# A change to a kernel

A Trainium2 kernel in raw Bass. Each change is traced through the code before it is run; then its result is given, and at the end why.

## The inputs

From the reference program:

~~~python
kernel_name = 'mk_gnn_preln_d4_gnn_r8_49b0ad'
~~~

The reference program's inputs, by name, type and shape:

~~~text
x: float32 [6250, 128]
src: int32 [206250]
dst: int32 [206250]
edge_attr_3: float32 [206250, 3]
edge_weight: float32 [206250]
L0_gnn_W: float32 [128, 128]
L0_gnn_attn_l: float32 [4, 32]
L0_gnn_attn_r: float32 [4, 32]
L0_gnn_bias: float32 [128]
L0_gnn_Wo: float32 [128, 128]
L0_gnn_bo: float32 [128]
L0_gnn_gamma: float32 [128]
L0_gnn_beta: float32 [128]
L1_gnn_weight: float32 [128, 128]
L1_gnn_lin1_w: float32 [128, 128]
L1_gnn_lin1_b: float32 [128]
L1_gnn_lin2_w: float32 [128, 128]
L1_gnn_lin2_b: float32 [128]
L2_gnn_W_up0: float32 [32, 32]
L2_gnn_W_up1: float32 [32, 32]
L2_gnn_mlp_w0: float32 [8, 64]
L2_gnn_mlp_b0: float32 [64]
L2_gnn_mlp_w1: float32 [64, 64]
L2_gnn_mlp_b1: float32 [64]
L2_gnn_mlp_w2: float32 [64, 128]
L2_gnn_mlp_b2: float32 [128]
L2_gnn_W_out0: float32 [64, 32]
L2_gnn_W_out1: float32 [64, 32]
L3_gnn_W: float32 [128, 128]
L3_gnn_bias: float32 [128]
L3_gnn_ln_gamma: float32 [128]
L3_gnn_ln_beta: float32 [128]
~~~

## The kernel

This version passes the check below. Parts that the changes do not touch are left out, as marked.

~~~python
import concourse.bass as bass
from concourse import mybir
from contextlib import ExitStack
import numpy as np
F32, BF16, I32 = mybir.dt.float32, mybir.dt.bfloat16, mybir.dt.int32
ALU = mybir.AluOpType
ACT = mybir.ActivationFunctionType
AX = mybir.AxisListType.X
P = 128
N = 6250
E = 206250
C = 128
H, F = 4, 32
NB = 8
HID = 64
TN = (N + P - 1) // P
NPAD = (TN + 1) * P
TG = 7
U = 4
B0 = 32
PIECE = 8
T = 51 * B0
GROUPS = T // U
EDGE_GROUPS = -(-E // (P * U))
LOOP = -(-E // (P * U * 2))
BATCHES = -(-E // (P * B0))
W0 = 2 * H + C
W1 = C + 1
COPIES = U
# ... lines 30 to 33 left out
TP = 102
# ... lines 35 to 50 left out
        self.eng, self.sem, self.done, self.step, self.per = eng, sem, 0, None, 0
    def loop(self, step, per):
        self.step, self.per, self.n = step, per, 0
# ... lines 54 to 56 left out
        self.step = None
# ... lines 58 to 65 left out
def wait_over(eng, sem, value):
    if not isinstance(value, int) or value > 0:
        eng.wait_ge(sem, value)
def ring(eng, total, slots, step):
    with eng.Fori(0, total // slots) as g:
        for r in range(slots):
            step(slots * g + r, g, r)
    for n in range(total - total % slots, total):
        step(n, n // slots, n % slots)
def peeled_ring(eng, total, slots, step):
    for n in range(slots):
        step(n, 0, n)
    with eng.Fori(1, total // slots) as g:
        for r in range(slots):
# ... lines 80 to 85 stand in the diff
    ctx = ExitStack()
    def dram(name, shape, dt=F32):
        return nc.dram_tensor(name, shape, dt, kind="Internal").ap()
    table0 = dram("table0", [NPAD, W0])
    limbs0 = dram("limbs0", [NPAD, 3 * H], BF16)
    table1 = dram("table1", [NPAD, W1])
    table2 = dram("table2", [NPAD, C])
    table3 = dram("table3", [NPAD, C])
# ... lines 94 to 98 left out
    basis = dram("basis", [GROUPS * 2 * NB, 2 * P])
    used_sems = []
    with ctx:
# ... lines 102 to 108 left out
        def alloc(stack):
            def sb(name, shape, dt=F32):
                return stack.enter_context(nc.sbuf_tensor(name, shape, dt))
            def ps(name, shape, dt=F32):
                return stack.enter_context(nc.psum_tensor(name, shape, dt))
            def one_sem(name):
                used_sems.append(stack.enter_context(nc.semaphore(name)))
                return used_sems[-1]
            def sem(name, n=None):
                return one_sem(name) if n is None else [one_sem(f"{name}{i}") for i in range(n)]
            return sb, ps, sem
        sb, _, _ = alloc(ctx)
        def pool_sems(name, n):
# ... lines 122 to 128 stand in the diff
        ACC = sb("ACC", [P, 2, NPAD])
        SRC = sb("SRC", [P, T])
        REL = sb("REL", [P, T])
        DINV = sb("DINV", [P, TN])
        RSTD = sb("RSTD", [P, TN])
        D0 = sb("D0", [1, T], I32)
        ident = K[:, CI:CJ]
        lane = K[:, CJ:CT]
        def nodes(table, width):
            return table[0:TN * P, :].rearrange("(t p) c -> p t c", p=P)[:, :, 0:width]
        def one_hots(dst, n, numbers=lane):
            return nc.vector.tensor_tensor(
                dst, numbers.unsqueeze(1).to_broadcast([P, dst.shape[1], P]),
                REL[:, bass.ds(n * dst.shape[1], dst.shape[1])].unsqueeze(2).to_broadcast([P, dst.shape[1], P]),
                ALU.is_equal)
        def windows(eng, tile):
            _, firsts = nc.values_load_multi_w_load_instructions(
                D0[0:1, bass.ds(tile, U)], engines=(eng.engine,), min_val=0, max_val=N,
                skip_runtime_bounds_check_because="a dst is a node number, and padding edges end at N")
            return firsts
        def flat(ap):
            return ap.rearrange("t e -> (t e)").rearrange("(p k) -> p k", p=P)
        def node_stage(L, width, table, load, n_load, prepare, ones=0, extra=None, scale=None, clear=False, limbs=None):
            with ExitStack() as st:
                sb, ps, sem = alloc(st)
                hn = HN[:, 0:TN * C].rearrange("p (t c) -> p t c", t=TN)
                TAB = sb(f"TAB{L}", [P, TN, width + ones])
                sq = TAB[:, :, 0:C]
                WT = sb(f"WT{L}", [P, width])
                WX = sb(f"WX{L}", [P, 2 * C])
# ... lines 159 to 164 left out
                s_w, s_chain, s_var, s_sqrt, s_rows, s_t, s_ht, s_prod, s_tab, s_done, s_ones, s_out = (sem(f"{n}_{L}") for n in (
# ... lines 166 to 171 left out
                with nc.Block() as block:
                    @block.sync
                    def _(sp):
# ... lines 175 to 177 left out
                        sp.wait_ge(s_w, 16 * n_load)
                        sp.wait_ge(s_done, steps)
# ... lines 180 to 187 left out
                        sp.wait_ge(s_out, 32 if limbs is None else 64)
                    @block.vector
                    def _(dve):
# ... lines 191 to 193 left out
                        dve.wait_ge(s_w, 16 * n_load)
# ... lines 195 to 239 left out
                    def _(pe):
                        with pe.Fori(0, steps) as g:
                            pe.wait_ge(s_rows, g + 1)
                            for i in range(TG):
                                last = nc.tensor.transpose(psT[:, i, :], turn[:, i, :], ident)
                            last.then_inc(s_t, 1)
                            pe.wait_ge(s_ht, g + 1)
                            for i in range(TG):
                                if extra is None:
                                    last = nc.tensor.matmul(psM[:, i, 0:width], turned[:, i, :], WT[:, :], start=True, stop=True)
                                else:
                                    nc.tensor.matmul(psM[:, i, 0:C], turned[:, i, :], WT[:, :], start=True, stop=True)
                                    nc.tensor.matmul(psM[:, i, C:2 * C], turned[:, i, :], WX[:, 0:C], start=True, stop=True)
                                    last = nc.tensor.matmul(psT[:, i, :], turned[:, i, :], WX[:, C:2 * C], start=True, stop=True)
                            last.then_inc(s_prod, 1)
                            pe.wait_ge(s_done, g + 1)
        def join(L, table, TAB, WT, load, prepare, update, project=None, first=None, pool=None, act_first=None, hn=None, turned=None, scale=None):
            steps, half = TN // TG, 4
            width = TAB.shape[2]
            with ExitStack() as st:
                sb, ps, sem = alloc(st)
# ... lines 261 to 267 left out
                s_chain, s_tiny, s_hn, s_sq, s_std, s_t, s_turned, s_prod, s_done, s_ones, s_out = (sem(f"{n}_j{L}") for n in (
                    "s_chain", "s_tiny", "s_hn", "s_sq", "s_std", "s_t", "s_turned", "s_prod", "s_done", "s_ones", "s_out"))
                def tiles(g):
# ... lines 271 to 276 left out
                with nc.Block() as block:
# ... lines 278 to 320 left out
                    def _(act):
# ... lines 322 to 324 left out
                        for g in range(steps):
# ... lines 326 to 328 left out
                            for i in range(TG):
                                at = g * TG + i
                                last = nc.scalar.activation(junk[:, i, :], centred(g)[:, i, :], ACT.Square, accum_out=RSTD[:, at:at + 1])
# ... lines 332 to 335 left out
                            own = turnedR[:, g % 2, :] if turned is None else turned[:, g * TG * P:(g + 1) * TG * P]
# ... lines 337 to 377 left out
        def prepare0(link, WT, WX):
            for i in range(2):
                part = WX[:, i * C:(i + 1) * C]
# ... lines 381 to 383 left out
        with staged:
            sb, ps, sem = alloc(staged)
            TT = T // TP
# ... lines 387 to 391 left out
            with ExitStack() as st:
                sb, ps, sem = alloc(st)
# ... lines 394 to 402 left out
                s_const, s_in, s_x, s_pad, s_float, s_chain, s_none, s_edge, s_ends, s_rel, s_rowm, s_marks = (sem(n + "_m") for n in (
                    "s_const", "s_in", "s_x", "s_pad", "s_float", "s_chain", "s_none", "s_edge", "s_ends", "s_rel", "s_rowm", "s_marks"))
                half = TN // 2
                with nc.Block() as block:
                    @block.sync
                    def _(sp):
                        sp.dma_start(edge_i[:, :, :], a["dst_rows"].rearrange("(p t) e -> p t e", p=TP)).then_inc(s_edge, 16)
                        sp.dma_start(X[:, 0:half, :], a["x"][0:half * P, :].rearrange("(t p) c -> p t c", p=P)).then_inc(s_x, 16)
                        first, last = a["dst_first"], a["dst_last"]
# ... lines 412 to 536 left out
                    def load(n, g, r):
                        sp.wait_ge(s_batch, n + 1)
                        sp.dma_start(index[:, r, :], a["src_batches"][bass.ds(n, 1), :, :].rearrange("b p t -> (b p) t")).then_inc(s_index[r], 16)
                        for h in range(H):
                            sp.dma_start(marks[h * B0:(h + 1) * B0, r, :], edge_marks[bass.ds(n * B0, B0), :]).then_inc(s_marks[r], 16)
                        sp.dma_start(rowm[:, r, :], tile_marks[bass.ds(n, 1), :]).then_inc(s_rowm[r], 16)
                        for q in range(pieces):
                            for k in range(q * PIECE, (q + 1) * PIECE):
                                if k % U == 0:
                                    firsts = windows(sp, n * B0 + k)
                                sp.dma_start(er[:, r, k, :], limbs0[bass.ds(firsts[k % U], P), :]).then_inc(s_erw[r], 16)
                        for q in range(pieces):
                            wait_over(sp, s_hotT, (n - 1) * pieces + (q + 1))
                            sp.dma_start(relB[q], rel_f[bass.ds(n * B0 + q * PIECE, PIECE), :].rearrange("t e -> (t e)").unsqueeze(0).to_broadcast([P, PIECE * P])).then_inc(s_rel[q], 16)
# ... lines 551 to 582 left out
                    def step(n, g, r):
                        for q in range(pieces):
                            act.wait_ge(s_rel[q], 16 * n + 16)
                            wait_over(act, s_turned, n * pieces + (q - 1))
                            own = hotT[:, q % 2, :, :].rearrange("p t e -> p (t e)")
                            nc.scalar.activation(relB[q], relB[q], ACT.Abs, bias=K[:, CN:CN + 1]).then_inc(s_abs, 1)
                            act.wait_ge(s_abs, n * pieces + (q + 1))
                            nc.scalar.activation(own, relB[q], ACT.Relu, bias=K[:, C1:C1 + 1], scale=-1.0).then_inc(s_hotT, 1)
                        act.wait_ge(s_peak, n + 1)
                        nc.scalar.activation(decay[:, :], decay[:, :], ACT.Exp).then_inc(s_decay, 1)
                        act.wait_ge(s_shift, n + 1)
                        nc.scalar.activation(weight[:, :], weight[:, :], ACT.Exp).then_inc(s_exp, 1)
# ... lines 595 to 682 left out
                    def add(n, s, first, end):
                        for k in range(first, end):
                            if k % U == 0:
                                add.firsts = windows(dve, n * B0 + k)
                            at = add.firsts[k % U]
                            if k == 0:
                                node = ACC[:, 0, bass.ds(at, 1)]
                                link(nc.vector.tensor_scalar(node, node, fadeC[:, s:s + 1], None, ALU.mult))
                            dve.wait_ge(s_sum, n * B0 + (k + 1))
                            own = ACC[:, 0, bass.ds(at, P)]
                            nc.vector.tensor_tensor(own, own, psA[:, k % 4, 0:P], ALU.add).then_inc(s_free, 1)
                            dve.wait_ge(s_free, n * B0 + (k + 5))
                        if end == B0:
                            dve.sem_inc(s_batch, 1)
                    def step(n, g, r, s, tiles=B0):
                        chunk(n + 1, g if r < R - 1 else g + 1, (r + 1) % R, 1 - s, lambda first, end: add(n, s, first, end), tiles)
# ... lines 699 to 750 left out
                    def sums(n, r, s, first, end):
                        for k in range(first, end):
                            if k % (B0 // 4) == 0:
                                pe.wait_ge(s_msg, 4 * n + (1 + k // (B0 // 4)))
                            pe.wait_ge(s_free, n * B0 + (k + 1))
                            nc.tensor.matmul(psA[:, k % 4, 0:P], rows[:, r, k, 0:C], hots[s][:, k, :], start=True, stop=True).then_inc(s_sum, 1)
                    def step(n, g, r, s):
                        chunk(n + 1, g if r < R - 1 else g + 1, (r + 1) % R, 1 - s, lambda first, end: sums(n, r, s, first, end))
# ... lines 759 to 767 left out
        with spanning:
            sb, ps, sem = alloc(spanning)
            unit = sb("unit", [P, T, 3])
            LIN = ACC[:, 1, 0:TN * C].rearrange("p (t c) -> p t c", t=TN)
            second = ExitStack()
            with second:
# ... lines 774 to 777 left out
                with ExitStack() as st:
                    sb, ps, sem = alloc(st)
                    TAB = sb("TAB1", [P, TN, W1])
                    WT = sb("WT1", [P, C])
# ... lines 782 to 892 left out
                with ExitStack() as st:
# ... lines 894 to 907 left out
                    WX = sb("WX1", [P, 2 * C])
                    tileT = sb("tileT1", [P, P])
                    bias = sb("bias1", [P, 2, C])
# ... lines 911 to 918 left out
                    numbers, below = psK[:, 0, :], psK[:, 1, :]
# ... lines 920 to 930 left out
                    with nc.Block() as block:
                        @block.sync
                        def _(sp):
# ... lines 934 to 937 left out
                            def load(n, g, r):
                                sp.wait_ge(s_done, n + 1)
                                sp.dma_start(srow[:, r, :, :].rearrange("p u e -> p (u e)"), src_f[bass.ds(n * U, U), :].rearrange("t e -> (t e)").unsqueeze(0).to_broadcast([P, U * P])).then_inc(s_srow[r], 16)
                                firsts = windows(sp, n * U)
                                for u in range(U):
                                    sp.dma_start(win[:, r, u, :], table1[bass.ds(firsts[u], P), :]).then_inc(s_win[r], 16)
                                if r == R - 1:
                                    sp.wait_ge(s_basis, g + 1)
                                    sp.dma_start(basis[bass.ds(g * RB, RB), :], radius[:, :]).then_inc(s_stored, 16)
                                    sp.wait_ge(s_stored, 16 * g + 16)
                                    lengths(g + 1)
# ... lines 949 to 961 left out
                        def _(dve):
# ... lines 963 to 974 left out
                            def lengths3(g):
                                own = unit[:, bass.ds(g * piece, piece), :]
                                link(nc.vector.tensor_tensor(square[:, :, :], own, own, ALU.mult))
                                nc.vector.reduce_sum(length[:, :], square[:, :, :], axis=AX).then_inc(s_long, 1)
                            def directions(g):
                                own = unit[:, bass.ds(g * piece, piece), :]
# ... lines 981 to 984 left out
                            def step(n, g, r, linears=False, pieces=False):
# ... lines 986 to 1003 left out
                                for u in range(U):
                                    last = nc.vector.tensor_scalar(hotW[:, s, u, :], lane, REL[:, bass.ds(n * U + u, 1)],
# ... lines 1006 to 1048 left out
                            def step(n, g, r, linears=False, pieces=False):
                                    s = r % 2
                                    if r == 0:
                                        act.wait_ge(s_clip, g + 1)
                                        nc.scalar.activation(radius[:, :], radius[:, :], ACT.Square, bias=K[0:RB, CR:CR + 1],
                                                             scale=float(NB - 1)).then_inc(s_square, 1)
                                        act.wait_ge(s_square, g + 1)
                                        nc.scalar.activation(radius[:, :], radius[:, :], ACT.Exp, scale=-0.5).then_inc(s_exp, 1)
                                    if r == 0 and linears:
                                        wait_over(act, s_lin, g)
                                        nc.scalar.copy(tileT[:, :], HN[:, bass.ds(g * P, P)]).then_inc(s_tile, 1)
                                    if r == 2 and pieces:
                                        act.wait_ge(s_long, g + 1)
                                        nc.scalar.activation(length[:, :], length[:, :], ACT.Sqrt).then_inc(s_unit, 1)
                                    act.wait_ge(s_mix, n + 1)
                                    nc.scalar.copy(mix[:, s, :, :], psX[:, :, :]).then_inc(s_mixed, 1)
                                    act.wait_ge(s_rows, n + 1)
                                    for u in range(U):
                                        wait_over(act, s_added[u], 16 * n - 16)
                                    nc.scalar.copy(sums[:, s, :, :], psV[:, s, :, 0:W1]).then_inc(s_done, 1)
# ... lines 1069 to 1083 left out
                        def _(pe):
                            def step(n, g, r, linears=False):
# ... lines 1086 to 1094 left out
                                    for u in range(U):
                                        last = nc.tensor.matmul(psX[:, u, :], hotW[:, s, u, :], same[:, s, u, :], start=True, stop=True)
                                    pe.wait_ge(s_node, n + 1)
                                    for u in range(U):
                                        last = nc.tensor.matmul(psD[:, 0:TN], hotB[:, s, u, :], hotA[:, s, u, :], start=False, stop=False, skip_group_check=True)
# ... lines 1100 to 1103 left out
                                    for u in range(U):
                                        last = nc.tensor.matmul(psV[:, s, u, 0:W1], mix[:, s, u, :], win[:, r, u, :], start=True, stop=True)
# ... lines 1106 to 1117 left out
                        def _(pool):
                            def step(n, g, r):
                                    s = r % 2
                                    pool.wait_ge(s_index, n + 1)
                                    pool.wait_ge(s_done, n + (R + 1))
                                    for u in range(U):
                                        wait_over(pool, s_added[u], 16 * n)
                                        pool.nop(nofuse=True)
                                        nc.gpsimd.indirect_dma_start(
                                            out=sums1[u][:, :], in_=sums[:, s, u, :], in_offset=None, compute_op=ALU.add,
                                            out_offset=bass.IndirectOffsetOnAxis(ap=index[:, s, u:u + 1], axis=0)).then_inc(s_added[u], 16)
                            pool.wait_ge(s_clear, 16 * COPIES)
                            peeled_ring(pool, EDGE_GROUPS, R, step)
                            for u in range(U):
                                pool.wait_ge(s_added[u], 16 * EDGE_GROUPS)
            third = ExitStack()
            with third:
                sb, ps, sem = alloc(third)
                w0 = sb("w0_2", [2 * NB, P])
                w1 = sb("w1_2", [P, P])
                w2 = sb("w2_2", [P, 2, P])
                b01 = sb("b01_2", [P, 2])
                b2 = sb("b2_2", [P, P])
                with ExitStack() as st:
                    sb, ps, sem = alloc(st)
                    TAB = HN[:, 0:TN * C].rearrange("p (t c) -> p t c", t=TN)
                    WT = sb("WT2", [P, C])
                    WX = sb("WX2", [P, C])
                    slots = 3
                    part = sb("part1", [P, slots, COPIES, TG, W1])
                    s_set, s_in, s_pair, s_used, s_zero = (sem(n + "_f1") for n in ("s_set", "s_in", "s_pair", "s_used", "s_zero"))
                    s_part = sem("s_part_f1", slots)
                    def load2(sp):
                        def parts(g):
                            if g >= slots:
                                sp.wait_ge(s_used, g - slots + 1)
                            for k in range(COPIES):
                                sp.dma_start(part[:, g % slots, k, :, :], sums1[k][g * TG * P:(g + 1) * TG * P, :].rearrange("(t p) c -> p t c", p=P)).then_inc(s_part[g % slots], 16)
                        parts(0)
                        sp.wait_ge(s_set, 1)
                        sp.dma_start(WX[0:F, 0:F], a["L2_gnn_W_up0"]).then_inc(s_in, 16)
                        for c in range(3):
                            sp.dma_start(WX[F + c:C:3, F * (c + 1):F * (c + 2)], a["L2_gnn_W_up1"]).then_inc(s_in, 16)
                        for i in range(2):
                            half = slice(i * HID, (i + 1) * HID)
                            sp.dma_start(w0[i * NB:(i + 1) * NB, half], a["L2_gnn_mlp_w0"]).then_inc(s_in, 16)
                            sp.dma_start(w1[half, half], a["L2_gnn_mlp_w1"]).then_inc(s_in, 16)
                            sp.dma_start(w2[half, i, :], a["L2_gnn_mlp_w2"]).then_inc(s_in, 16)
                            sp.dma_start(b01[half, 0:1], a["L2_gnn_mlp_b0"].unsqueeze(1)).then_inc(s_in, 16)
                            sp.dma_start(b01[half, 1:2], a["L2_gnn_mlp_b1"].unsqueeze(1)).then_inc(s_in, 16)
                        sp.dma_start(b2[:, :], a["L2_gnn_mlp_b2"].unsqueeze(0).to_broadcast([P, P])).then_inc(s_in, 16)
                        for g in range(1, TN // TG):
                            parts(g)
                    def prepare2(link):
# ... lines 1172 to 1174 left out
                        nc.vector.memset(w2[:, :, :], 0.0).then_inc(s_set, 1)
                        nc.vector.wait_ge(s_in, 16 * 15)
                        link(nc.vector.tensor_scalar(WT[:, :], WX[:, :], float(F ** -0.5), None, ALU.mult))
                    def update2(link, g):
                        at = slice(g * TG, (g + 1) * TG)
                        one, two, three_, four = (part[:, g % slots, k, :, :] for k in range(COPIES))
                        nc.vector.wait_ge(s_part[g % slots], 16 * COPIES * (g // slots + 1))
# ... lines 1182 to 1184 left out
                        nc.vector.tensor_tensor(X[:, at, :], X[:, at, :], one[:, :, 0:C], ALU.add)
                        link(nc.vector.tensor_tensor(LIN[:, at, :], LIN[:, at, :], one[:, :, C:W1].to_broadcast([P, TG, C]), ALU.mult))
                        nc.vector.tensor_tensor(X[:, at, :], X[:, at, :], LIN[:, at, :], ALU.add).then_inc(s_used, 1)
                        nc.vector.wait_ge(s_used, g + 1)
                    def zeros2(pool):
                        nc.gpsimd.memset(ACC[:, 0, :], 0.0)
                        for g in range(TN // TG):
                            pool.wait_ge(s_used, g + 1)
                            end = (g + 1) * TG * P if g + 1 < TN // TG else NPAD
                            nc.gpsimd.memset(ACC[:, 1, g * TG * P:end], 0.0)
                    join(2, table2, TAB, WT, load2, prepare2, update2, pool=zeros2)
# ... lines 1196 to 1215 stand in the diff
                    s_index, s_base = sem("s_index_e2"), sem("s_base_e2", R)
                    with nc.Block() as block:
# ... lines 1218 to 1234 stand in the diff
                                    nc.gpsimd.indirect_dma_start(
                                        out=rows[:, n % R, u, :], out_offset=None, in_=table2[:, :],
                                        in_offset=bass.IndirectOffsetOnAxis(ap=index[:, at:at + 1], axis=0)).then_inc(s_rows[n % R], 16)
                            for r in range(R):
# ... lines 1239 to 1276 stand in the diff
                                dve.wait_ge(s_dot, 2 * n + 1)
                                nc.vector.tensor_tensor(dot[:, :, 0, :], dot[:, :, 0, :], dot[:, :, 1, :], ALU.add).then_inc(s_dot, 1)
                                dve.wait_ge(s_q1, n + 1)
                                nc.vector.tensor_tensor(m1, q1[:, :, :].unsqueeze(2).to_broadcast([P, U, 3, F]), along, ALU.mult)
                                add(before, firsts, 1)
                                dve.wait_ge(s_dot, 2 * n + 2)
                                nc.vector.tensor_tensor(dot[:, :, 1, :], dot[:, :, 0, :], dot[:, :, 2, :], ALU.add).then_inc(s_dot3, 1)
                                nc.vector.tensor_tensor(m2, weights[2].unsqueeze(2).to_broadcast([P, U, 3, F]), vectors, ALU.mult)
                                add(before, firsts, 2)
                                nc.vector.tensor_tensor(mid[:, s, :, 0:F], weights[0], scalars, ALU.mult)
# ... lines 1287 to 1335 stand in the diff
            own = sb("own3", [P, TN, C])
            rowsB = sb("rowsB3", [P, 3, C])
            with ExitStack() as st:
                sb, ps, sem = alloc(st)
                WA = sb("WA2", [P, 2, C])
                WT = sb("WT3", [P, C])
                wst = sb("wst2", [P, 2, F])
                psU = ps("psU2", [P, 2, 8 * C])
                s_in, s_ready, s_proj, s_added = (sem(n + "_f2") for n in ("s_in", "s_ready", "s_proj", "s_added"))
                def load_out(sp):
                    sp.dma_start(wst[0:2 * F, 0, :], a["L2_gnn_W_out0"]).then_inc(s_in, 16)
                    for part in range(2):
                        for c in range(3):
                            block, at = divmod(2 + 3 * part + c, 4)
                            sp.dma_start(wst[at * F:(at + 1) * F, block, :], a["L2_gnn_W_out1"][part * F:(part + 1) * F, :]).then_inc(s_in, 16)
                    sp.dma_start(WT[:, :], a["L3_gnn_W"]).then_inc(s_in, 16)
                def prepare_out(link):
# ... lines 1353 to 1356 left out
                    for part in range(2):
                        for c in range(3):
                            block, at = divmod(2 + 3 * part + c, 4)
                            rows = slice(at * F, (at + 1) * F)
# ... lines 1361 to 1365 left out
                def project_out(pe, g):
                    if g > 1:
                        pe.wait_ge(s_added, g - 1)
                    for i in range(TG):
                        cols = slice((g * TG + i) * P, (g * TG + i + 1) * P)
                        nc.tensor.matmul(psU[:, g % 2, i * C:(i + 1) * C], ACC[:, 0, cols], WA[:, 0, :], start=True, stop=False)
                        done = nc.tensor.matmul(psU[:, g % 2, i * C:(i + 1) * C], ACC[:, 1, cols], WA[:, 1, :], start=False, stop=True)
                    done.then_inc(s_proj, 1)
                def update_out(link, g):
                    at = slice(g * TG, (g + 1) * TG)
                    nc.vector.wait_ge(s_proj, g + 1)
                    nc.vector.tensor_tensor(X[:, at, :], X[:, at, :], psU[:, g % 2, 0:TG * C].rearrange("p (t c) -> p t c", t=TG), ALU.add).then_inc(s_added, 1)
                    nc.vector.wait_ge(s_added, g + 1)
                join(3, table3, own[:, :, :], WT, load_out, prepare_out, update_out, project=project_out, first=first_out,
                     hn=HN[:, 0:TN * C].rearrange("p (t c) -> p t c", t=TN), scale=DINV)
# ... lines 1381 to 1394 stand in the diff
                hn = HN[:, 0:TN * C].rearrange("p (t c) -> p t c", t=TN)
                with nc.Block() as block:
                    @block.sync
                    def _(sp):
                        sp.dma_start(index[:, :], a["src_cols"]).then_inc(s_index, 16)
                        for i, name in enumerate(("bias", "ln_gamma", "ln_beta")):
                            sp.dma_start(rowsB[:, i, :], a["L3_gnn_" + name].unsqueeze(0).to_broadcast([P, C])).then_inc(s_rowsB, 16)
                        sp.wait_ge(s_index, 16)
                    @block.gpsimd
# ... lines 1404 to 1410 stand in the diff
                                nc.gpsimd.indirect_dma_start(
                                    out=rows[:, n % R, u, :], out_offset=None, in_=table3[:, :],
                                    in_offset=bass.IndirectOffsetOnAxis(ap=index[:, at:at + 1], axis=0)).then_inc(s_rows[n % R], 16)
                        for r in range(R):
                            pool.wait_ge(s_rows[r], 16 * U * uses(EDGE_GROUPS, R, r))
                    @block.scalar
                    def _(act):
                        for j in range(TN):
                            done = nc.scalar.activation(own[:, j, :], own[:, j, :], ACT.Identity, scale=DINV[:, j:j + 1])
                            if j % TG == TG - 1:
                                done.then_inc(s_own, 1)
                        for j in range(TN):
                            done = nc.scalar.activation(hn[:, j, :], hn[:, j, :], ACT.Relu, scale=RSTD[:, j:j + 1])
                            if j % TG == TG - 1:
                                done.then_inc(s_gate, 1)
                    @block.vector
                    def _(dve):
# ... lines 1428 to 1471 stand in the diff
                mean = sb("mean_f3", [P, TN])
                var = sb("var_f3", [P, TN])
                tiny = sb("tiny_f3", [P, 1])
                junk = sb("junk_f3", [P, TG, C])
                psT = ps("psT_f3", [P, 2, 8, C])
                (s_chain, s_tiny, s_turn, s_agg, s_mid, s_sq, s_std, s_root, s_even, s_sum, s_out) = (sem(n + "_f3") for n in (
                    "s_chain", "s_tiny", "s_turn", "s_agg", "s_mid", "s_sq", "s_std", "s_root", "s_even", "s_sum", "s_out"))
                steps = TN // TG
                def tiles(g):
                    return slice(g * TG, (g + 1) * TG)
                with nc.Block() as block:
                    @block.sync
                    def _(sp):
                        for g in range(steps):
                            sp.wait_ge(s_sum, g + 1)
                            end = min((g + 1) * TG, TN - 1)
                            sp.dma_start(out[g * TG * P:end * P, :].rearrange("(t p) c -> p t c", p=P), X[:, g * TG:end, :]).then_inc(s_out, 16)
                        sp.dma_start(out[(TN - 1) * P:N, :], X[0:N - (TN - 1) * P, TN - 1, :]).then_inc(s_out, 16)
# ... lines 1490 to 1500 left out
                    def _(act):
# ... lines 1502 to 1507 left out
                        for g in range(steps):
                            act.wait_ge(s_mid, g + 1)
# ... lines 1510 to 1516 left out
                            nc.scalar.activation(var[:, tiles(g)], var[:, tiles(g)], ACT.Sqrt, bias=tiny[:, 0:1], scale=1.0 / C).then_inc(s_std, 1)
# ... lines 1518 to 1521 left out
                    def _(dve):
# ... lines 1523 to 1526 left out
                        def root(g):
                            dve.wait_ge(s_std, g + 1)
                            nc.vector.reciprocal(var[:, tiles(g)], var[:, tiles(g)]).then_inc(s_root, 1)
                        def close(g):
# ... lines 1531 to 1533 left out
                            nc.vector.scalar_tensor_tensor(X[:, tiles(g), :], AGG[:, tiles(g), :], 0.0, X[:, tiles(g), :], ALU.max, ALU.add).then_inc(s_sum, 1)
# ... lines 1535 to 1580 left out
~~~

## The check

Each version is built for the chip and then run in the instruction-level simulator with its race detector on. The run must end, and the outputs must be finite and agree with the reference within bounds. A version can fail by a data race, a semaphore race, a deadlock, NaN or inf, wrong values, a read of memory that it has not written, or a refusal by the build. The simulator fills memory that was never written with NaN and refuses most reads of bytes that still belong to an earlier tile. The race detector takes semaphore waits and drains, with what follows from them, as order. Queue order serves between TensorE's matmuls and transposes, except in the row-tile case below; on another engine it does not order a compute instruction's write after an earlier compute instruction's read, whatever the distance. It also counts as data races, when nothing orders them, two engines on one PSUM bank and 32-partition quadrant, reads included; two matmuls from different row tiles of one tiling mode into one bank and quadrant; and two Pool instructions in which different Q7 cores both read or both write the same 16 partitions, the cores being counted from each operand's start partition. A wait on an engine's compute instruction covers its earlier compute instructions. Most reads of SBUF or PSUM bytes last written under another tensor's name are refused, padding included.

## Change 1, to the kernel above

~~~diff
--- before.py
+++ after.py
@@ -80,6 +80,9 @@
             step(slots * g + r, g, r)
     for n in range(total - total % slots, total):
         step(n, n // slots, n % slots)
+def straight(total, slots, step):
+    for n in range(total):
+        step(n, n // slots, n % slots)
 def uses(total, slots, r):
     return (total - r + slots - 1) // slots
 def build(nc, a, out):
@@ -122,7 +125,7 @@
             return [ctx.enter_context(nc.semaphore(f"{name}{i}")) for i in range(n)]
         s_marked, s_clear = pool_sems("s_marked", 1)[0], pool_sems("s_clear", 1)[0]
         gathered0, scattered1 = pool_sems("gathered0_", 3), pool_sems("scattered1_", U)
-        gathered2, gathered3 = pool_sems("gathered2_", 4), pool_sems("gathered3_", 4)
+        gathered2, gathered3 = pool_sems("gathered2_", 6), pool_sems("gathered3_", 8)
         K = sb("K", [P, CEND])
         X = sb("X", [P, TN, C])
         HN = sb("HN", [P, NPAD])
@@ -1196,20 +1199,21 @@
                 clear_semaphores()
                 with ExitStack() as st:
                     sb, ps, sem = alloc(st)
-                    R = 4
+                    R = 6
+                    RS = 3
                     last = EDGE_GROUPS - 1
                     index = sb("index2", [P, T], I32)
                     rows = sb("rows2", [P, R, U, C])
                     base = sb("base2", [2 * NB, R, 2 * P])
                     h1 = sb("h1_2", [P, 2 * P])
-                    h2 = sb("h2_2", [P, 2, 2 * P])
-                    hot = sb("hot2", [P, 2, U, P])
-                    mid = sb("mid2", [P, 2, U, 2 * C])
+                    h2 = sb("h2_2", [P, 2 * P])
+                    hot = sb("hot2", [P, RS, U, P])
+                    mid = sb("mid2", [P, RS, U, 2 * C])
                     q1 = sb("q1_2", [P, U, F])
                     dot = sb("dot2", [P, U, 3, F])
                     psA = ps("psA2", [P, 2, 2 * P])
-                    psW = ps("psW2", [P, 2, U, P])
-                    psS = ps("psS2", [P, 4, 2, 2 * P])
+                    psW = ps("psW2", [P, RS, U, P])
+                    psS = ps("psS2", [P, 2, U, 2, P])
                     (s_h0, s_h1, s_h1p, s_h2, s_open, s_bias, s_hot, s_w, s_mid, s_sum, s_free, s_dot, s_dot3, s_q1) = (sem(n + "_e2") for n in (
                         "s_h0", "s_h1", "s_h1p", "s_h2", "s_open", "s_bias", "s_hot", "s_w", "s_mid", "s_sum", "s_free", "s_dot", "s_dot3", "s_q1"))
                     s_rows = gathered2
@@ -1218,17 +1222,18 @@
                         @block.sync
                         def _(sp):
                             sp.dma_start(index[:, :], a["src_cols"]).then_inc(s_index, 16)
-                            def load(n, g, r):
-                                sp.wait_ge(s_mid, n + 1)
-                                sp.dma_start(base[:, r, :], basis[bass.ds(n * 2 * NB, 2 * NB), :]).then_inc(s_base[r], 16)
-                            ring(sp, EDGE_GROUPS, R, load)
+                            for n in range(EDGE_GROUPS):
+                                if n >= R:
+                                    sp.wait_ge(s_h0, n - R + 1)
+                                sp.dma_start(base[:, n % R, :], basis[n * 2 * NB:(n + 1) * 2 * NB, :]).then_inc(s_base[n % R], 16)
                             for r in range(R):
                                 sp.wait_ge(s_base[r], 16 * uses(EDGE_GROUPS, R, r))
                         @block.gpsimd
                         def _(pool):
                             pool.wait_ge(s_index, 16)
                             for n in range(EDGE_GROUPS):
-                                pool.wait_ge(s_mid, n + 1)
+                                if n >= R:
+                                    pool.wait_ge(s_mid, n - R + 1)
                                 pool.nop(nofuse=True)
                                 for u in range(U):
                                     at = n * U + u
@@ -1239,38 +1244,44 @@
                                 pool.wait_ge(s_rows[r], 16 * U * uses(EDGE_GROUPS, R, r))
                         @block.scalar
                         def _(act):
-                            act.wait_ge(s_open, 1)
-                            for n in range(EDGE_GROUPS):
-                                if n > 1:
-                                    act.wait_ge(s_mid, n + (R - 1))
-                                nc.scalar.activation(psW[:, n % 2, :, :], b2[:, :].unsqueeze(1).to_broadcast([P, U, P]), ACT.Identity).then_inc(s_bias, 1)
+                            def bias(n):
+                                if n >= RS:
+                                    act.wait_ge(s_mid, n - RS + 1)
+                                nc.scalar.activation(psW[:, n % RS, :, :], b2[:, :].unsqueeze(1).to_broadcast([P, U, P]), ACT.Identity).then_inc(s_bias, 1)
+                            def first(n):
                                 act.wait_ge(s_h0, n + 1)
                                 nc.scalar.activation(h1[:, :], psA[:, 0, :], ACT.Silu, bias=b01[:, 0:1]).then_inc(s_h1, 1)
+                            def second(n):
                                 act.wait_ge(s_h1p, n + 1)
-                                nc.scalar.activation(h2[:, n % 2, :], psA[:, 1, :], ACT.Silu, bias=b01[:, 1:2]).then_inc(s_h2, 1)
+                                nc.scalar.activation(h2[:, :], psA[:, 1, :], ACT.Silu, bias=b01[:, 1:2]).then_inc(s_h2, 1)
+                            act.wait_ge(s_open, 1)
+                            for i in range(-RS - 2, EDGE_GROUPS):
+                                for ahead, part in ((RS, bias), (RS + 1, second), (RS + 2, first)):
+                                    if 0 <= i + ahead <= last:
+                                        part(i + ahead)
                         @block.vector
                         def _(dve):
-                            dve.sem_inc(s_mid, R)
-                            dve.sem_inc(s_free, 4)
                             def add(n, firsts, u):
-                                if firsts is not None:
+                                if n >= 0:
                                     dve.wait_ge(s_sum, n * U + (u + 1))
-                                    dve.wait_ge(s_free, n * U + (u + 4))
+                                    if n * U + u > 0:
+                                        dve.wait_ge(s_free, n * U + u)
                                     own = ACC[:, :, bass.ds(firsts[u], P)]
-                                    nc.vector.tensor_tensor(own, own, psS[:, u, :, 0:P], ALU.add).then_inc(s_free, 1)
-                            def messages(n, g, r, before=None):
-                                s = r % 2
+                                    nc.vector.tensor_tensor(own, own, psS[:, n % 2, u, :, :], ALU.add).then_inc(s_free, 1)
+                            def messages(n):
+                                s, r, g, before = n % RS, n % R, n // R, n - 2
                                 one_hots(hot[:, s, :, :], n).then_inc(s_hot, 1)
                                 dve.wait_ge(s_rows[r], 16 * U * g + 16 * U)
                                 scalars = rows[:, r, :, 0:F]
                                 vectors = rows[:, r, :, F:C].rearrange("p u (c k) -> p u c k", c=3)
-                                along = unit[:, bass.ds(n * U, U), :].unsqueeze(3).to_broadcast([P, U, 3, F])
+                                along = unit[:, n * U:(n + 1) * U, :].unsqueeze(3).to_broadcast([P, U, 3, F])
                                 m1 = mid[:, s, :, 2 * F:5 * F].rearrange("p u (c k) -> p u c k", c=3)
                                 m2 = mid[:, s, :, 5 * F:8 * F].rearrange("p u (c k) -> p u c k", c=3)
                                 weights = [psW[:, s, :, i * F:(i + 1) * F] for i in range(4)]
-                                dve.wait_ge(s_mid, n + R)
+                                if n > 0:
+                                    dve.wait_ge(s_mid, n)
                                 nc.vector.tensor_tensor(dot[:, :, :, :], vectors, along, ALU.mult).then_inc(s_dot, 1)
-                                firsts = None if before is None else windows(dve, before * U)
+                                firsts = windows(dve, before * U) if before >= 0 else None
                                 dve.wait_ge(s_w, n + 1)
                                 nc.vector.tensor_tensor(q1[:, :, :], weights[1], scalars, ALU.mult).then_inc(s_q1, 1)
                                 add(before, firsts, 0)
@@ -1287,49 +1298,46 @@
                                 dve.wait_ge(s_dot3, n + 1)
                                 nc.vector.tensor_tensor(mid[:, s, :, F:2 * F], weights[3], dot[:, :, 1, :], ALU.mult).then_inc(s_mid, 1)
                                 add(before, firsts, 3)
-                            def step(n, g, r):
-                                if isinstance(n, int) and n == last:
-                                    firsts = windows(dve, n * U)
-                                    for u in range(U):
-                                        add(n, firsts, u)
-                                else:
-                                    messages(n + 1, g if r < R - 1 else g + 1, (r + 1) % R, n)
-                            messages(0, 0, 0)
-                            ring(dve, EDGE_GROUPS, R, step)
+                            for n in range(EDGE_GROUPS):
+                                messages(n)
+                            for n in (last - 1, last):
+                                firsts = windows(dve, n * U)
+                                for u in range(U):
+                                    add(n, firsts, u)
                         @block.tensor
                         def _(pe):
-                            def radial(n, g, r, between=(lambda: None, lambda: None)):
-                                pe.wait_ge(s_base[r], 16 * g + 16)
-                                nc.tensor.matmul(psA[:, 0, :], w0[:, :], base[:, r, :], start=True, stop=True).then_inc(s_h0, 1)
-                                between[0]()
+                            def sums(n):
+                                pe.wait_ge(s_hot, n + 1)
+                                pe.wait_ge(s_mid, n + 1)
+                                for u in range(U):
+                                    if n > 1:
+                                        pe.wait_ge(s_free, (n - 2) * U + (u + 1))
+                                    for b in range(2):
+                                        done = nc.tensor.matmul(psS[:, n % 2, u, b, :], mid[:, n % RS, u, b * C:(b + 1) * C], hot[:, n % RS, u, :], start=True, stop=True)
+                                    done.then_inc(s_sum, 1)
+                            def weights(n):
+                                pe.wait_ge(s_bias, n + 1)
+                                pe.wait_ge(s_h2, n + 1)
+                                for j in range(2):
+                                    done = nc.tensor.matmul(psW[:, n % RS, j:U:2, :], h2[:, j * P:(j + 1) * P], w2[:, :, :], start=False, stop=False, skip_group_check=True)
+                                done.then_inc(s_w, 1)
+                            def second(n):
                                 pe.wait_ge(s_h1, n + 1)
+                                if n > 0:
+                                    pe.wait_ge(s_h2, n)
                                 nc.tensor.matmul(psA[:, 1, :], w1[:, :], h1[:, :], start=True, stop=True).then_inc(s_h1p, 1)
-                                between[1]()
-                                pe.wait_ge(s_h2, n + 1)
-                                pe.wait_ge(s_bias, n + 1)
-                                for j in range(2):
-                                    done = nc.tensor.matmul(psW[:, r % 2, j:U:2, :], h2[:, r % 2, j * P:(j + 1) * P], w2[:, :, :], start=False, stop=False, skip_group_check=True)
-                                done.then_inc(s_w, 1)
-                            def sums(n, r, tiles):
-                                for u in tiles:
-                                    pe.wait_ge(s_free, n * U + (u + 1))
-                                    for b in range(2):
-                                        done = nc.tensor.matmul(psS[:, u, b, 0:P], mid[:, r % 2, u, b * C:(b + 1) * C], hot[:, r % 2, u, :], start=True, stop=True)
-                                    done.then_inc(s_sum, 1)
-                            def step(n, g, r):
-                                pe.wait_ge(s_hot, n + 1)
-                                pe.wait_ge(s_mid, n + (R + 1))
-                                if isinstance(n, int) and n + 2 > last:
-                                    sums(n, r, range(U))
-                                else:
-                                    radial(n + 2, g if r < R - 2 else g + 1, (r + 2) % R,
-                                           (lambda: sums(n, r, range(0, U // 2)), lambda: sums(n, r, range(U // 2, U))))
-                            for s in range(2):
+                            def first(n):
+                                pe.wait_ge(s_base[n % R], 16 * (n // R) + 16)
+                                if n > 0:
+                                    pe.wait_ge(s_h1, n)
+                                nc.tensor.matmul(psA[:, 0, :], w0[:, :], base[:, n % R, :], start=True, stop=True).then_inc(s_h0, 1)
+                            for s in range(RS):
                                 done = nc.tensor.matmul(psW[:, s, :, :].rearrange("p u c -> p (u c)"), ident, K[:, 0:U * P], start=True, stop=True)
                             done.then_inc(s_open, 1)
-                            radial(0, 0, 0)
-                            radial(1, 0, 1)
-                            ring(pe, EDGE_GROUPS, R, step)
+                            for i in range(-RS - 2, EDGE_GROUPS):
+                                for ahead, part in ((0, sums), (RS, weights), (RS + 1, second), (RS + 2, first)):
+                                    if 0 <= i + ahead <= last:
+                                        part(i + ahead)
         closing = ExitStack()
         with closing:
             sb, ps, sem = alloc(closing)
@@ -1381,14 +1389,14 @@
             clear_semaphores()
             with ExitStack() as st:
                 sb, ps, sem = alloc(st)
-                R = 4
-                last = EDGE_GROUPS - 1
+                R = 8
+                RS = 3
                 index = sb("index3", [P, T], I32)
                 rows = sb("rows3", [P, R, U, C])
-                hot = sb("hot3", [P, 2, U, P])
-                psS = ps("psS3", [P, 4, 512])
+                hot = sb("hot3", [P, RS, U, P])
+                psS = ps("psS3", [P, 4, U, P])
                 numbers = ps("psK3", [P, 512])[:, 0:P]
-                s_chain, s_hot, s_sum, s_free, s_done = (sem(n + "_e3") for n in ("s_chain", "s_hot", "s_sum", "s_free", "s_done"))
+                s_chain, s_hot, s_sum, s_free = (sem(n + "_e3") for n in ("s_chain", "s_hot", "s_sum", "s_free"))
                 s_rows = gathered3
                 s_index = sem("s_index_e3")
                 s_rowsB, s_own, s_gate = (sem(n + "_e3") for n in ("s_rowsB", "s_own", "s_gate"))
@@ -1404,7 +1412,8 @@
                     def _(pool):
                         pool.wait_ge(s_index, 16)
                         for n in range(EDGE_GROUPS):
-                            pool.wait_ge(s_done, n + 1)
+                            if n >= R:
+                                pool.wait_ge(s_sum, (n - R + 1) * U)
                             pool.nop(nofuse=True)
                             for u in range(U):
                                 at = n * U + u
@@ -1428,44 +1437,39 @@
                         link = Chain(dve, s_chain)
                         nc.vector.tensor_copy(numbers, lane)
                         link(nc.vector.memset(ACC[:, 0, :], 0.0))
-                        dve.sem_inc(s_done, R)
-                        dve.sem_inc(s_free, 4)
-                        one_hots(hot[:, 0, :, :], 0, numbers).then_inc(s_hot, 1)
-                        def add(n, g, r):
-                            if not (isinstance(n, int) and n == last):
-                                one_hots(hot[:, (r + 1) % 2, :, :], n + 1, numbers).then_inc(s_hot, 1)
+                        def adds(n):
                             firsts = windows(dve, n * U)
                             for u in range(U):
                                 dve.wait_ge(s_sum, n * U + (u + 1))
-                                own = ACC[:, 0, bass.ds(firsts[u], P)]
-                                nc.vector.tensor_tensor(own, own, psS[:, u, 0:P], ALU.add).then_inc(s_free, 1)
-                                dve.wait_ge(s_free, n * U + (u + 5))
-                            dve.sem_inc(s_done, 1)
-                        dve.wait_ge(s_rowsB, 48)
-                        with dve.Fori(0, TN // TG) as g:
-                            for r in range(R):
-                                add(R * g + r, g, r)
-                                at = bass.ds(g * TG, TG)
-                                if r == 1:
-                                    dve.wait_ge(s_own, g + 1)
-                                    nc.vector.tensor_tensor(own[:, at, :], own[:, at, :], rowsB[:, 0, :].unsqueeze(1).to_broadcast([P, TG, C]), ALU.add)
-                                if r == 3:
-                                    dve.wait_ge(s_gate, g + 1)
-                                    nc.vector.tensor_tensor(X[:, at, :], X[:, at, :], hn[:, at, :], ALU.add)
-                        with dve.Fori(TN // TG, EDGE_GROUPS // R) as g:
-                            for r in range(R):
-                                add(R * g + r, g, r)
-                        for n in range(EDGE_GROUPS // R * R, EDGE_GROUPS):
-                            add(n, n // R, n % R)
+                                if n * U + u > 0:
+                                    dve.wait_ge(s_free, n * U + u)
+                                total = ACC[:, 0, bass.ds(firsts[u], P)]
+                                nc.vector.tensor_tensor(total, total, psS[:, n % 4, u, :], ALU.add).then_inc(s_free, 1)
+                        for n in range(EDGE_GROUPS):
+                            one_hots(hot[:, n % RS, :, :], n, numbers).then_inc(s_hot, 1)
+                            if n > 1:
+                                adds(n - 2)
+                            g, r = divmod(n, 4)
+                            at = slice(g * TG, (g + 1) * TG)
+                            if n == 0:
+                                dve.wait_ge(s_rowsB, 48)
+                            if g < TN // TG and r == 1:
+                                dve.wait_ge(s_own, g + 1)
+                                nc.vector.tensor_tensor(own[:, at, :], own[:, at, :], rowsB[:, 0, :].unsqueeze(1).to_broadcast([P, TG, C]), ALU.add)
+                            if g < TN // TG and r == 3:
+                                dve.wait_ge(s_gate, g + 1)
+                                nc.vector.tensor_tensor(X[:, at, :], X[:, at, :], hn[:, at, :], ALU.add)
+                        adds(EDGE_GROUPS - 2)
+                        adds(EDGE_GROUPS - 1)
                     @block.tensor
                     def _(pe):
-                        def sums(n, g, r):
+                        for n in range(EDGE_GROUPS):
                             pe.wait_ge(s_hot, n + 1)
-                            pe.wait_ge(s_rows[r], 16 * U * g + 16 * U)
+                            pe.wait_ge(s_rows[n % R], 16 * U * (n // R) + 16 * U)
                             for u in range(U):
-                                pe.wait_ge(s_free, n * U + (u + 1))
-                                nc.tensor.matmul(psS[:, u, 0:P], rows[:, r, u, :], hot[:, r % 2, u, :], start=True, stop=True).then_inc(s_sum, 1)
-                        ring(pe, EDGE_GROUPS, R, sums)
+                                if n >= 4:
+                                    pe.wait_ge(s_free, (n - 4) * U + (u + 1))
+                                nc.tensor.matmul(psS[:, n % 4, u, :], rows[:, n % R, u, :], hot[:, n % RS, u, :], start=True, stop=True).then_inc(s_sum, 1)
             with ExitStack() as st:
                 sb, ps, sem = alloc(st)
                 AGG = ACC[:, 1, 0:TN * C].rearrange("p (t c) -> p t c", t=TN)
~~~

### Trace

1. Hunks in order.
- Adds `straight`, which no printed line calls.
- `gathered2` grows to 6 semaphores, `gathered3` to 8.
- Layer 2 buffers: R=6, RS=3; `h2` single; `hot2` and `mid2` get 3 slots; `psW2` [P,3,U,P]; `psS2` [P,2,U,2,P]; `psA2` is unchanged at [P,2,256].
- SP: unrolled `base` loads, waiting on `s_h0`.
- Pool: waits `s_mid >= n-R+1`, no pre-increment.
- ScalarE: split into `bias`, `second`, `first`, software-pipelined.
- VectorE: pre-increments removed, `add` lags two groups, `psS[:, n % 2, u]`.
- TensorE: `sums`, `weights`, `second`, `first`, pipelined, with new waits.
- Layer 3 buffers: R=8, RS=3, `psS3` [P,4,U,P], `s_done` removed.
- Layer 3 Pool waits on `s_sum`; VectorE and TensorE unrolled with a lag of two.

2. Constants. EDGE_GROUPS = ceil(206250/512) = 403, last = 402, TN = 49, NPAD = 6400, T = 1632. The highest tile index is 402·4+3 = 1611 < 1632. `basis` has 408·16 rows, and the last read ends at 403·16.

3. PSUM, layer 2. `psA2` is 2·256·4 = 2048 B, one bank if aligned, with both halves inside it. `psW2` is 3·2048 B, three banks. `psS2` is 2·4·2·128·4 = 8192 B, four banks. The total is 16384 B, exactly the 16 KiB of a partition; the old total was also 1+2+4 = 7 banks or, with [P,4,2,256], 8192 B for `psS`, so 14336 B. It fits only if nothing else is live, and no PSUM tensor is printed in `spanning` or `third`. In `psS2`, slot s covers banks 2s and 2s+1, with u=0,1 in the first and u=2,3 in the second. Layer 3: `psS3` four banks, one per slot, plus `psK3`: five banks.

4. SBUF growth, layer 2: rows +4096, base +2048, h2 −1024, hot +2048, mid +4096, about 11 KiB. Live items in print: ACC 51200, HN 25600, X 25088, unit 19584, SRC, REL, D0 and index 6528 each, rows 12288, base 6144, hot 6144, mid 12288: about 185 KiB before `K` and the small tensors. `K`'s width is in lines left out, so the total cannot be formed.

5. Does the pipelined order deadlock? TensorE at i runs sums(i), weights(i+3), second(i+4), first(i+5). ScalarE runs bias(i+3), second(i+4), first(i+5). Start: i=−5 gives PE first(0), then ACT first(0). At i=−4, PE second(0) waits `s_h1 >= 1`, met; first(1) waits `s_h1 >= 1`. bias(i+3) waits `s_mid >= i+1`, messages(i), which needs `s_w >= i+1`, issued at i−3. messages(n) calls add(n−2), which needs sums(n−2), which needs messages(n−2) and add(n−4). Every wait points back to an earlier trip, so no cycle forms.

6. Does `psA` get two engines in one bank at once? PE second(n) writes `psA[:, 1, :]` after `s_h1 >= n+1` and `s_h2 >= n`. PE first(n+1) follows it on the queue and writes `psA[:, 0, :]` after `s_base` and `pe.wait_ge(s_h1, n)` with its own n, i.e. `s_h1 >= n+1`. ACT second(n) reads `psA[:, 1, :]` after `s_h1p >= n+1`.
 - Trip i=−4: PE second(0) raises `s_h1p` to 1. PE first(1) waits `s_base[1] >= 16` and `s_h1 >= 1`, the latter already met, and writes bytes 0..1023 of the bank.
 - ACT second(0), released by `s_h1p = 1`, reads bytes 1024..2047 of the same bank on all 128 partitions.
 - Nothing makes first(1) wait for `s_h2 >= 1`, and ACT second(0) does not wait for `s_h0 >= 2`; that wait belongs to ACT first(1), which comes after it.
 - In the old `radial`, the next write of `psA[:, 0, :]` came after `pe.wait_ge(s_h2, n + 1)`; that ordering went with the removed block.
 - The Trainium skill, "PSUM — Partial Sum Buffer", states that a bank is 2 KiB and that two engines on one bank and quadrant collide even at disjoint columns.
 The pair is unordered on every trip: n=200 pairs ACT second(200) with PE first(201), and the last pairs second(401) with first(402). This is a bank conflict.

7. Could alignment split the halves? The lines of the previous block's allocation are left out. With 16384 B in use, `psA2` must start at byte 0, so both halves lie in bank 0.

8. `h1` and `h2`. ACT first(n) overwrites `h1` after `s_h0 >= n+1`; PE first(n) completes after PE second(n−1), since matmuls finish in program order. ACT second(n) writes `h2` after `s_h1p >= n+1`, and weights(n−1) precedes PE second(n) on the queue. Both are ordered.

9. `psW`. bias(n) waits for messages(n−3), whose last instruction reads weights[3] and raises `s_mid`. The opening matmuls with `start=True` cover all three banks over 512 columns, so the bits are set for the later `start=False` writes. weights(n) waits `s_bias >= n+1`.

10. `psS2`. sums(n), u=0, waits `s_free >= (n−2)·4+1`, so by that wait alone only add(n−2,0) is known done. add(n−2,1) reads u=1 of the same slot, in the same bank as u=0. At n=2, sums(2) waits `s_mid >= 3`; messages(2) issues add(0,0..2) before its `s_mid` instruction, so those are covered. add(0,3) comes after it and reads bank 2s+1, while sums(2) u=2 needs only `s_free >= 3` and writes that bank: a second conflict. Also add(n,0) starts at `s_sum >= 4n+1`, but by then messages(n+2) has waited `s_w >= n+3`, issued at i=n−1, before sums(n), so u=1 may still be written during the read.

11. `hot2` and `mid2`. messages(n) rewrites slot n%3, last read by sums(n−3); messages(n−1) ran add(n−3,3) behind `s_sum >= 4(n−3)+4`. Ordered. `rows` and `base` are closed by `s_mid >= n−R+1` and `s_h0 >= n−R+1`.

12. Layer 3. adds(n−2), u=0, reads bank (n−2)%4 at `s_sum >= 4(n−2)+1` while u=1..3 of that group write the same bank, with no wait for them: another bank conflict, met later. `hot3` slot reuse is covered by adds(n−3) in the previous trip, and `rows3` by `s_sum >= (n−R+1)·4`.

13. Build risks. The unrolled `windows` calls load registers about 400 times per block; what the builder does with their lifetime is not printed. Ten more minus four, six extra semaphores are small against the 256 on the core, of which some are reserved.

14. Weighing. A refusal for registers or SBUF is possible but rests on unprinted facts. The `psA` bank conflict of step 6 is certain on every schedule and arises at trip i=−4 of layer 2, before the `psS2` and `psS3` conflicts. The forecast is a data race on `psA2`'s bank between ScalarE's second(0) and TensorE's first(1).

Verdict before the run: it fails with a data race (chance of passing: 3 in 100).

### Result

The version failed with a data race.

~~~text
PsumBankConflict: PSUM bank conflict (core 0): Activation READ(psA2) and the earlier PE WRITE(psA2) both use PSUM bank 0, partitions 0-31, and nothing orders them: the earlier instruction is PE instruction #9070 and engine Activation is only synchronized with PE instructions through #9069.
Prior Instruction I-42585 :  PE Matmult wait:S[s_h1_e2]>=1 out=[dt.float32@psA2_set:[[512, 128], [1, 256]]] in=[dt.float32@base2_set+256:[[1536, 16], [1, 256]], dt.float32@w0_2_set:[[128, 16], [1, 128]]] start_tensor_calc=True stop_tensor_calc=True tile_size=(32, 128) tile_position=(0, 0)  update:S[s_h0_e2]++1
Current Instruction I-18803 : ACT Activation wait:S[s_h1p_e2]>=1 out=[dt.float32@h2_2_set:[[256, 128], [1, 256]]] in=[dt.float32@psA2_set+256:[[512, 128], [1, 256]], dt.float32@b01_2_set+1:[[2, 128], [1, 1]], 1, 0] func=ActivationFunctionType.Silu  update:S[s_h2_e2]++1
~~~

## Trying a fix

Step 6 found it: Activation's `psA2` read is second(0), PE #9070 is first(1), and Activation reaches only #9069, second(0). TensorE's `first(n)` must wait for `s_h2 >= n`. Steps 10 and 12 name the same slip in `psS2` and `psS3`; both are mended by bank.

~~~diff
--- before.py
+++ after.py
@@ -1264,5 +1264,5 @@
                             def add(n, firsts, u):
                                 if n >= 0:
-                                    dve.wait_ge(s_sum, n * U + (u + 1))
+                                    dve.wait_ge(s_sum, n * U + (u // 2 * 2 + 2))
                                     if n * U + u > 0:
                                         dve.wait_ge(s_free, n * U + u)
@@ -1312,5 +1312,5 @@
                                 for u in range(U):
                                     if n > 1:
-                                        pe.wait_ge(s_free, (n - 2) * U + (u + 1))
+                                        pe.wait_ge(s_free, (n - 2) * U + (u // 2 * 2 + 2))
                                     for b in range(2):
                                         done = nc.tensor.matmul(psS[:, n % 2, u, b, :], mid[:, n % RS, u, b * C:(b + 1) * C], hot[:, n % RS, u, :], start=True, stop=True)
@@ -1330,5 +1330,5 @@
                                 pe.wait_ge(s_base[n % R], 16 * (n // R) + 16)
                                 if n > 0:
-                                    pe.wait_ge(s_h1, n)
+                                    pe.wait_ge(s_h2, n)
                                 nc.tensor.matmul(psA[:, 0, :], w0[:, :], base[:, n % R, :], start=True, stop=True).then_inc(s_h0, 1)
                             for s in range(RS):
@@ -1441,5 +1441,5 @@
                             firsts = windows(dve, n * U)
                             for u in range(U):
-                                dve.wait_ge(s_sum, n * U + (u + 1))
+                                dve.wait_ge(s_sum, n * U + U)
                                 if n * U + u > 0:
                                     dve.wait_ge(s_free, n * U + u)
~~~

`s_h2 >= n` puts first(n) after ScalarE's second(n-1), which also follows its first(n-1). The pair counts order both directions on each `psS2` bank; in `psS3`, `s_hot >= n+1` already covers adds(n-4). The new risk is a cycle, but add(n-2, 3) needs only sums(n-2), and ScalarE's second(i+4) needs only messages(i), so none forms. No space is added. A fault in a left-out line or a further hidden race remains possible. Chance of passing: 87 in 100.

The patched version passed the check.

The pass bears out the added orders together, simulator only, not a chip. The patch cures: `first(n)` no longer overlaps ScalarE's `second(n-1)`, and adds start later. The `psS2` and `psS3` edits were not tested alone. The forecast's "needs only" is false twice: `add(n-2, 3)` also waits for `s_free >= (n-2) * U + 3`, and `second(i+4)` for `s_h1p >= i+5`. The forecast allows for faults in left-out lines. No further place shows in print.

## Why change 1 failed

The deciding rule is the message's, and the Trainium skill, "PSUM — Partial Sum Buffer", agrees: two engines on one bank and quadrant collide even at disjoint columns. The original kernel has the same `psA2` shape, but there each `radial` passed `pe.wait_ge(s_h2, n + 1)` before the next write of half 0. Its `psS2` and `psS3` gave each `u` a bank of its own.

A chip could be harmed too (not run): where the two accesses overlap in time, the skill reports a collision error, status 1004, and mostly wrong data for the colliding reader.

The trace in hindsight. The forecast was right, and step 6 decided it. Four details are false, none of them decisive. Step 4's items sum to 184448 bytes, about 180 KiB, not 185. Step 5's "Every wait points back to an earlier trip" is false: `weights(i+3)` waits for `bias(i+3)` of the same trip, though no cycle forms. In step 9 the instruction that raises `s_mid` is not the last of `messages`: `add(before, firsts, 3)` follows it, though nothing after it in `messages` reads `psW`. Step 13's semaphore count omits two more in `s_base`, so layer 2 holds eight more, not six. Steps 4 and 13 rested on left-out lines and unknown builder behaviour; the run reached the simulator, so SBUF, the full 16384 bytes of PSUM and the registers all fit. The further conflicts of steps 10 and 12 are not in the message, and no run showed them alone. The patched version orders those accesses by bank: `add` waits for `s_sum` at `n * U + (u // 2 * 2 + 2)`, `sums` for `s_free` at `(n - 2) * U + (u // 2 * 2 + 2)`, and layer 3's `adds` for `s_sum` at `n * U + U`. In layer 3 TensorE's wait on `s_hot` already held the other direction.

To carry over. When a change removes waits between engines that use PSUM, or packs slices into fewer banks, map every PSUM slice to its 2 KiB bank and 32-partition quadrants. Then check that waits still order every two accesses by different engines to one bank and quadrant, even where the slices do not overlap.
